# A change to a kernel

A Trainium2 kernel in raw Bass. Each change is traced through the code before it is run; then its result is given, and at the end why.

## The inputs

From the reference program:

~~~python
kernel_name = 'mk_conv_preact_d4_conv_nhwc96_e064d3'
~~~

The reference program's inputs, by name, type and shape:

~~~text
x: float32 [8, 64, 64, 96]
L0_conv_in_proj_w: float32 [384, 96]
L0_conv_conv_w: float32 [192, 1, 3, 3]
L0_conv_conv_b: float32 [192]
L0_conv_x_proj_w: float32 [4, 48, 192]
L0_conv_dt_proj_w: float32 [4, 192, 16]
L0_conv_dt_proj_b: float32 [4, 192]
L0_conv_A_logs: float32 [768, 16]
L0_conv_Ds: float32 [768]
L0_conv_ln_gamma: float32 [192]
L0_conv_ln_beta: float32 [192]
L0_conv_out_proj_w: float32 [96, 192]
L1_conv_in_proj_w: float32 [384, 96]
L1_conv_conv_w: float32 [192, 1, 3, 3]
L1_conv_conv_b: float32 [192]
L1_conv_x_proj_weight: float32 [4, 38, 192]
L1_conv_dt_projs_weight: float32 [4, 192, 6]
L1_conv_dt_projs_bias: float32 [4, 192]
L1_conv_A_logs: float32 [768, 16]
L1_conv_Ds: float32 [768]
L1_conv_out_norm_w: float32 [192]
L1_conv_out_norm_b: float32 [192]
L1_conv_out_proj_w: float32 [96, 192]
L2_conv_in_proj_w: float32 [384, 96]
L2_conv_conv_w: float32 [192, 1, 3, 3]
L2_conv_conv_b: float32 [192]
L2_conv_x_proj_w: float32 [4, 38, 192]
L2_conv_dt_projs_w: float32 [4, 192, 6]
L2_conv_dt_projs_b: float32 [4, 192]
L2_conv_A_logs: float32 [4, 192, 16]
L2_conv_Ds: float32 [4, 192]
L2_conv_ln_g: float32 [192]
L2_conv_ln_b: float32 [192]
L2_conv_out_proj_w: float32 [96, 192]
L3_conv_W_in: float32 [384, 96]
L3_conv_conv_w: float32 [192, 3]
L3_conv_conv_b: float32 [192]
L3_conv_W_x: float32 [38, 192]
L3_conv_W_dt: float32 [192, 6]
L3_conv_b_dt: float32 [192]
L3_conv_A_log: float32 [192, 16]
L3_conv_D: float32 [192]
L3_conv_W_out: float32 [96, 192]
~~~

## The kernel

This version passes the check below. Parts that the changes do not touch are left out, as marked.

~~~python
from contextlib import ExitStack
import numpy as np
import concourse.bass as bass
from concourse import mybir
F32 = mybir.dt.float32
BF16 = mybir.dt.bfloat16
ALU = mybir.AluOpType
ACT = mybir.ActivationFunctionType
P = 128
NBATCH, SIDE, DM = 8, 64, 96
L = SIDE * SIDE
DI = 2 * DM
NS = 16
RMAX = 16
PAIRS = NBATCH // 2
TILES = 3
BANK = 512
BANKS_L = L // BANK
ROWS_PER_BANK = BANK // SIDE
CH = 1024
HALVES = CH // BANK
NCH = L // CH
PAD = SIDE + 2
GN_EPS = LN_EPS = 1e-5
KINDS = ["cross", "snake", "cross", "causal"]
# ... lines 26 to 33 stand in the diff
    if kind != "snake":
        return [(slice(0, SIDE), natural[:, a:b, :])]
    lo, hi = SIDE - 1 - a, SIDE - 1 - b
    flipped = natural[:, lo:(hi if hi >= 0 else None):-1, 1::2]
    return [(slice(0, None, 2), natural[:, a:b, 0::2]), (slice(1, None, 2), flipped)]
def column_order(kind, image):
    if kind != "snake":
        return [(slice(0, SIDE), image.rearrange("p h w -> p w h"))]
    return [(slice(0, None, 2), image[:, 0::2, :].rearrange("p h w -> p w h")),
            (slice(1, None, 2), image[:, 1::2, ::-1].rearrange("p h w -> p w h"))]
def stage_semaphores(nc, ctx, names):
    return {n: ctx.enter_context(nc.semaphore(n)) for n in names.split()}
def clear(nc, sem):
    for s in sem.values():
        nc.sync.sem_clear(s)
    nc.all_engine_barrier()
def to_channels_stage(nc, T, x_in, x_t):
    names = ("tokens_in transposed copied tokens_used stored")
    blocks = L // P
    with ExitStack() as ctx:
        sem = stage_semaphores(nc, ctx, names)
        tokens = ctx.enter_context(nc.sbuf_tensor("tokens", [P, blocks, DM], F32))
        chan = ctx.enter_context(nc.sbuf_tensor("chan", [DM, L], F32))
        ps = ctx.enter_context(nc.psum_tensor("ps_t", [P, 2, BANK], F32))
        with nc.Block() as block:
            @block.sync
            def _(sp):
                with sp.Fori(0, NBATCH) as b:
# ... lines 62 to 67 left out
            def _(pe):
                pe.sem_inc(sem["tokens_used"], 1)
                with pe.Fori(0, NBATCH) as b:
                    pe.wait_ge(sem["tokens_in"], b * 16 + 16)
                    for c in range(BANKS_L):
                        pe.wait_ge(sem["copied"], b * BANKS_L + (c + 1))
                        for j in range(4):
                            mm = pe.transpose(ps[0:DM, c % 2, j * P:(j + 1) * P], tokens[:, 4 * c + j, :],
                                              T["ident"][:, :])
                            if j == 3:
                                mm.then_inc(sem["transposed"], 1)
                    pe.wait_ge(sem["transposed"], b * BANKS_L + BANKS_L)
                    pe.sem_inc(sem["tokens_used"], 1)
            @block.scalar
            def _(act):
                act.sem_inc(sem["copied"], 2)
                act.sem_inc(sem["stored"], 16)
# ... lines 85 to 91 left out
def setup_stage(nc, T, W, layers, neg_a):
    names = ("logs_in exp_done neg_done stored")
    with ExitStack() as ctx:
        sem = stage_semaphores(nc, ctx, names)
        cols = [DIRS[KINDS[n]] * TILES * NS for n in layers]
        logs = [ctx.enter_context(nc.sbuf_tensor(f"logs{n}", [P, c], F32)) for n, c in zip(layers, cols)]
        with nc.Block() as block:
            @block.sync
            def _(sp):
# ... lines 101 to 108 left out
            def _(act):
# ... lines 110 to 113 left out
            def _(dve):
# ... lines 115 to 118 left out
def expand_stage(nc, kind, T, W, x_t, useq, zgate):
    K = DIRS[kind]
# ... lines 121 to 127 left out
    with ExitStack() as ctx:
        sem = stage_semaphores(nc, ctx, names)
        def sb(name, shape, dt=F32):
            return ctx.enter_context(nc.sbuf_tensor(name + W["tag"], shape, dt))
# ... lines 132 to 142 left out
        ps = ctx.enter_context(nc.psum_tensor("ps_e" + W["tag"], [P, 4, BANK], F32))
# ... lines 144 to 151 left out
        with nc.Block() as block:
            @block.sync
            def _(sp):
# ... lines 155 to 178 left out
            def _(pe):
                pe.wait_ge(sem["w_in"], 48)
                with pe.Fori(0, PAIRS) as p:
# ... lines 182 to 189 left out
                    for t in range(TILES):
                        for which in range(2):
                            for c in range(BANKS_L):
                                cols = slice(c * BANK, (c + 1) * BANK)
                                pe.wait_ge(sem["ps_free"], p * PER + (m + 1))
                                o = which * DI
                                if t != 1:
                                    mm = pe.matmul(ps[:, m % 4, :], win[:, o:o + P], xn[:, t // 2, cols],
                                                   start=True, stop=True)
                                else:
                                    for b in range(2):
                                        mm = pe.matmul(ps[64 * b:64 * b + 64, m % 4, :], win[:, o + P:o + DI],
# ... lines 202 to 207 left out
            def _(act):
# ... lines 209 to 214 left out
                with act.Fori(0, PAIRS) as p:
# ... lines 216 to 222 left out
                    def take(t, which):
                        nonlocal m
                        for c in range(BANKS_L):
# ... lines 226 to 234 left out
                            else:
# ... lines 236 to 238 left out
                                dst = zb[:].rearrange("p (h w) -> p h w", w=SIDE)
# ... lines 240 to 242 left out
                                else:
                                    lo = SIDE - 1 - a
                                    hi = lo - ROWS_PER_BANK
# ... lines 246 to 253 left out
                    def first_sequence(t):
# ... lines 255 to 257 left out
                        dst = us[0][:].rearrange("p (h w) -> p h w", w=SIDE)
# ... lines 259 to 272 left out
            def _(dve):
# ... lines 274 to 278 left out
                with dve.Fori(0, PAIRS) as p:
# ... lines 280 to 290 left out
                    dve.tensor_tensor(dev[:], mv[:, :, 0], gmean[:], ALU.subtract).then_inc(sem["small"], 1)
                    dve.wait_ge(sem["small"], p * 5 + 2)
                    dve.tensor_tensor(dev[:], dev[:], dev[:], ALU.mult).then_inc(sem["small"], 1)
                    dve.wait_ge(sem["small"], p * 5 + 3)
                    dve.tensor_tensor(var[:], dev[:], mv[:, :, 1], ALU.add).then_inc(sem["centred"], 1)
                    dve.wait_ge(sem["group_ps"], p * 2 + 2)
                    dve.tensor_scalar(rstd[:], psg[0:DM, 2:4], GN_EPS, None, ALU.add).then_inc(sem["small"], 1)
# ... lines 298 to 300 left out
                    dve.scalar_tensor_tensor(out=nbias[:], in0=gmean[:], scalar=-1.0, in1=rstd[:], op0=ALU.mult,
                                             op1=ALU.mult).then_inc(sem["scale_ready"], 1)
                    for t in range(TILES):
# ... lines 304 to 306 left out
                        for tap in range(TAPS):
# ... lines 308 to 313 left out
                            if tap == 0:
                                dve.tensor_scalar(a, src, w, None, ALU.mult).then_inc(sem["conv_step"], 1)
                            else:
                                dve.wait_ge(sem["conv_step"], p * CONVS + (t * TAPS + tap))
                                dve.scalar_tensor_tensor(out=a, in0=src, scalar=w, in1=a, op0=ALU.mult,
                                                         op1=ALU.add).then_inc(sem["conv_step"], 1)
                        dve.wait_ge(sem["conv_step"], p * CONVS + (t + 1) * TAPS)
                        dve.sem_inc(sem["conv_free"], 1)
            @block.gpsimd
            def _(pool):
                if K == 1:
                    return
                with pool.Fori(0, PAIRS) as p:
                    for t in range(TILES):
                        pool.wait_ge(sem["silu_done"], p * TILES + (t + 3))
                        r = p * (TILES * (K - 1)) + t * (K - 1)
                        pool.wait_ge(sem["seq_out"], p * (16 * K * TILES) + 16 * K * (t + 1))
                        pool.sem_inc(sem["free_seen"], 1)
                        img = us[0][:].rearrange("p (h w) -> p h w", w=SIDE)
                        col = us[1][:].rearrange("p (w h) -> p w h", h=SIDE)
                        for rows, view in column_order(kind, img):
                            ins = pool.tensor_copy(col[:, :, rows], view)
                        ins.then_inc(sem["rotated"], 1)
                        pool.tensor_copy(us[2][:], us[0][:, ::-1]).then_inc(sem["rotated"], 1)
                        pool.wait_ge(sem["rotated"], r + 1)
                        pool.sem_inc(sem["free_seen"], 1)
                        pool.tensor_copy(us[3][:], us[1][:, ::-1]).then_inc(sem["rotated"], 1)
        clear(nc, sem)
def scan_stage(nc, kind, T, W, useq, neg_a, yseq):
    K = DIRS[kind]
# ... lines 344 to 397 stand in the diff
                def load(C, j):
                    sp.dma_start(u[j][:], useq[C].rearrange("t q l -> q t l")).then_inc(sem["x_full"], 16)
                    k = C // (PAIRS * NCH)
                    sp.dma_start(wx[j][:], W["wx"][k]).then_inc(sem["x_full"], 16)
                    sp.dma_start(wdt[j][:], W["wdt"][k]).then_inc(sem["x_full"], 16)
                    sp.dma_start(bdt[j][:], W["bdt"][k]).then_inc(sem["x_full"], 16)
# ... lines 404 to 410 stand in the diff
                load(0, 0)
                sp.dma_start(pick[:], W["pick"].bitcast(BF16)).then_inc(sem["pick_in"], 16)
                stack(0, 0)
# ... lines 414 to 420 stand in the diff
                                stack(C + 1, (q + 1) % 2)
                            sp.wait_ge(sem["y_copied"], C * TILES + (t + 2))
                            j = (q * TILES + t) % 2
                            sp.dma_start(yseq[C, t], ybuf[j][:]).then_inc(sem["y_even"] if j == 0 else sem["y_odd"], 16)
                sp.wait_ge(sem["y_even"], 8 * NC * TILES + 16)
                sp.wait_ge(sem["y_odd"], 8 * NC * TILES + 32)
                sp.wait_ge(sem["x_full"], 80 * (NC + 1))
# ... lines 428 to 699 stand in the diff
                    for e in events:
# ... lines 701 to 707 stand in the diff
    K = DIRS[kind]
    norm = kind != "causal"
    assert not (last and kind == "snake")
    names = ("w_in y_in y_used first_sum paired summed dsum x_in x_free gate_in0 gate_in1 centred_full "
             "squared var_full rooted inverted normed affine gated out_full out_free out_stored x_done "
             "x_stored")
    with ExitStack() as ctx:
        sem = stage_semaphores(nc, ctx, names)
        def sb(name, shape, dt=F32):
            return ctx.enter_context(nc.sbuf_tensor(name + W["tag"], shape, dt))
        yb = [sb(f"yb{k}", [P, L]) for k in range(K)]
        ub = sb("ub", [P, L])
        total = sb("total", [P, TILES, L])
        xr = sb("xr", [DM, 2, L])
# ... lines 722 to 726 left out
        zc = [sb(f"zc{j}", [P, TILES, BANK]) for j in range(2)]
        sq = sb("sq", [P, TILES, BANK])
        root = sb("root", [P, TILES, BANK])
        tn = sb("tn", [P, TILES, BANK])
        ob = sb("ob", [P, 2, 4, DM])
        cent = ctx.enter_context(nc.psum_tensor("cent" + W["tag"], [P, TILES, BANK], F32))
        varp = ctx.enter_context(nc.psum_tensor("varp" + W["tag"], [P, TILES, BANK], F32))
        outp = ctx.enter_context(nc.psum_tensor("outp" + W["tag"], [P, 2, BANK], F32))
        y_v = yseq.rearrange("(k p c) t q l -> k p c t q l", p=PAIRS, c=NCH)
        u_v = useq.rearrange("(k p c) t q l -> k p c t q l", p=PAIRS, c=NCH)
# ... lines 737 to 739 left out
        def store_tokens(sp, p, c):
            sp.wait_ge(sem["x_done"], p * NB + (c + 1))
            for b in range(2):
                sp.dma_start(out[p * 2 + b, c * BANK:(c + 1) * BANK, :].rearrange("(j q) d -> q j d", q=P),
                             ob[:, b]).then_inc(sem["out_stored"], 16)
        def residual(dve, p, c):
# ... lines 746 to 750 left out
            for b in range(2):
# ... lines 752 to 754 left out
                for cols, view in first_order(kind, img, (a, a + ROWS_PER_BANK)):
                    ins = dve.tensor_tensor(view, view, src[:, :, cols], ALU.add)
            ins.then_inc(sem["x_done"], 1)
        with nc.Block() as block:
            @block.sync
            def _(sp):
                for dst, name in ((wo, "wo"), (ds, "ds"), (lng, "lng"), (lnb, "lnb"), (centre_by, "centre"),
                                  (average_by, "average")):
                    sp.dma_start(dst[:], W[name]).then_inc(sem["w_in"], 16)
# ... lines 764 to 774 left out
                        sp.wait_ge(sem["gated"], p * NB + (c + 1))
# ... lines 776 to 791 left out
            def _(pe):
                def mix(dst, src_of, mats, ready_inc):
                    for d in range(TILES):
                        for n, s in enumerate(MATES[d]):
                            mm = pe.matmul(dst[:, d, :], mats[:, s, d, :], src_of(s), start=(n == 0),
# ... lines 797 to 801 left out
                def project(p, c):
                    pe.wait_ge(sem["gated"], p * NB + (c + 3))
# ... lines 804 to 807 left out
                    for b in range(2):
                        half = slice(64 * b, 64 * b + 64)
                        if not last:
                            pe.matmul(outp[0:DM, b, :], wo[:, 2 * b * DM:(2 * b + 1) * DM], tn[:, 2 * b, :],
                                      start=True, stop=False)
                            mm = pe.matmul(outp[0:DM, b, :], wo[half, DM:2 * DM], tn[half, 1, :],
                                           start=False, stop=True)
                        else:
                            for j in range(4):
# ... lines 817 to 821 left out
                                mm = pe.matmul(o, xr[:, b, c * BANK + j * P:c * BANK + (j + 1) * P],
# ... lines 823 to 841 left out
            def _(act):
# ... lines 843 to 850 left out
                            act.activation(root[:], varp[:], ACT.Sqrt, bias=T["eps"][:, 0:1]).then_inc(sem["rooted"], 1)
# ... lines 852 to 863 left out
            def _(dve):
# ... lines 865 to 874 left out
                with dve.Fori(0, PAIRS) as p:
                    dve.wait_ge(sem["gated"], p * NB + 2)
                    for t in range(TILES):
# ... lines 878 to 880 left out
                        def add(view, acc_view, i, done=False):
# ... lines 882 to 911 left out
            def _(pool):
                pool.sem_inc(sem["gated"], 2)
# ... lines 914 to 932 left out
                        pool.tensor_tensor(tn[:], src, zc[c % 2][:], ALU.mult).then_inc(sem["gated"], 1)
        clear(nc, sem)
def build(nc, args, out, layers=(0, 1, 2, 3)):
# ... lines 936 to 945 left out
    with ExitStack() as ctx:
        T = {}
        for name, shape, dt in (("ident", [P, P], F32), ("group", [DM, DM], F32),
                                ("eps", [P, 1], F32), ("zeros", [P, TILES * NS], F32)):
            T[name] = ctx.enter_context(nc.sbuf_tensor(f"t_{name}", shape, dt))
        loaded = ctx.enter_context(nc.semaphore("tables_in"))
        filled = ctx.enter_context(nc.semaphore("tables_filled"))
        with nc.Block() as block:
            @block.sync
            def _(sp):
# ... lines 956 to 959 left out
            def _(dve):
# ... lines 961 to 973 left out
def constants():
# ... lines 975 to 979 left out
    one = 0x3F80
    pick = np.zeros((3, 2, NS, TILES, NS, P), np.uint16)
# ... lines 982 to 992 left out
def layer_arrays(n, w):
    K = DIRS[KINDS[n]]
    xp, dt, db, al, dsk = w["xp"], w["dt"], w["db"], w["al"], w["ds"]
    R = dt.shape[2]
    wx = np.zeros((K, P, TILES, 96), np.float32)
    wdt = np.zeros((K, 32, TILES, P), np.float32)
# ... lines 999 to 1050 left out
~~~

## The check

Each version is built for the chip and then run in the instruction-level simulator with its race detector on. The run must end, and the outputs must be finite and agree with the reference within bounds. A version can fail by a data race, a semaphore race, a deadlock, NaN or inf, wrong values, a read of memory that it has not written, or a refusal by the build. The simulator fills memory that was never written with NaN and refuses most reads of bytes that still belong to an earlier tile.

## Change 1, to the kernel above

~~~diff
--- before.py
+++ after.py
@@ -26,8 +26,11 @@
 DIRS = {"cross": 4, "snake": 4, "causal": 1}
 STEPS = TILES * NS
 LAST_USE = (2, 1, 3)
-LAG, C_LAG = 4, 3
-XDBL_AFTER, DELTA_AFTER = 2, 6
+LAG, C_LAG, AHEAD, RING = 6, 4, 2, 3
+XDBL_AFTER = [(0, 11), (1, 1)]
+DELTA_AFTER = [(1, 7), (1, 12), (2, 3)]
+LOGS_AT = (2, 8)
+FINISH_AT = 10
 STORE_AT = 1
 def first_order(kind, natural, rows=(0, SIDE)):
     a, b = rows
@@ -344,54 +347,53 @@
     G = K * PAIRS
     NC = G * NCH
     BODY_CHUNKS = 2
-    BS = BODY_CHUNKS * STEPS
-    BT = BODY_CHUNKS * TILES
     events = []
     for q in range(BODY_CHUNKS):
         for t in range(TILES):
             for n in range(NS):
                 events.append(("step", q, t, n))
-                if t == TILES - 1 and n == XDBL_AFTER:
-                    events.append(("xdbl", q + 1, 0, 0))
-                if n == DELTA_AFTER:
-                    events.append(("delta", q + (t + 1) // TILES, (t + 1) % TILES, 0))
+                if (t, n) in XDBL_AFTER:
+                    events.append(("xdbl", q + 1, XDBL_AFTER.index((t, n)), 0))
+                if (t, n) in DELTA_AFTER:
+                    events.append(("delta", q + 1, DELTA_AFTER.index((t, n)), 0))
     NE = len(events)
+    EC = NE // BODY_CHUNKS
+    PRE = HALVES + TILES
+    step_at = [v for v, e in enumerate(events) if e[0] == "step"]
+    BS = len(step_at)
     def step_of(e):
         return e[1] * STEPS + e[2] * NS + e[3]
-    names = ("pick_in x_full b_full c_full b_multiplied c_copied decay_ready h_ready state_saved "
-             "state_zeroed gated reduced delta_full raw_ready clamped exp_ready log_ready softplus_step "
+    def projections_after(s):
+        return range(step_at[s] + 1, step_at[s + 1]) if s + 1 < len(step_at) else ()
+    def ahead(s, k, C0):
+        v = step_at[(s + k) % BS]
+        return events[v], C0 + BODY_CHUNKS * ((s + k) // BS), v
+    names = ("pick_in x_full slot_full c_full b_multiplied c_copied decay_ready h_ready state_saved "
+             "state_zeroed gated reduced raw_ready clamped exp_ready log_ready excess_step final_step "
              "delta_ready du_ready split_hi dts_ready rest_ready split_mid split_lo stacked y_copied "
              "y_even y_odd zeroed")
     with ExitStack() as ctx:
         sem = stage_semaphores(nc, ctx, names)
         def sb(name, shape, dt=F32):
             return ctx.enter_context(nc.sbuf_tensor(name + W["tag"], shape, dt))
+        def ring(name, n, shape=(P, CH), dt=F32):
+            return [sb(f"{name}{j}", list(shape), dt) for j in range(n)]
         pick = sb("pick", [96, TILES, NS, P], BF16)
-        u = [sb(f"u{j}", [P, TILES, CH]) for j in range(2)]
-        wx = [sb(f"wx{j}", [P, TILES, 96]) for j in range(2)]
-        wdt = [sb(f"wdt{j}", [32, TILES, P]) for j in range(2)]
-        bdt = [sb(f"bdt{j}", [P, TILES]) for j in range(2)]
-        na = [sb(f"na{j}", [P, TILES * NS]) for j in range(2)]
-        bc = [sb(f"bc{j}", [96, 2, CH], BF16) for j in range(2)]
+        u, wx, wdt = ring("u", 2, (P, TILES, CH)), ring("wx", 2, (P, TILES, 96)), ring("wdt", 2, (32, TILES, P))
+        bdt, na, bc = ring("bdt", 2, (P, TILES)), ring("na", 2, (P, TILES * NS)), ring("bc", 2, (96, 2, CH), BF16)
         hi, mid, lo = (sb(n, [64, CH], BF16) for n in ("hi", "mid", "lo"))
         rest = sb("rest", [64, CH])
-        dts = [sb(f"dts{j}", [32, CH]) for j in range(2)]
-        raw, clamp, ex, ln, one = (sb(n, [P, CH]) for n in ("raw", "clamp", "ex", "ln", "one"))
-        delta = [sb(f"delta{j}", [P, CH]) for j in range(2)]
-        du = [sb(f"du{j}", [P, CH]) for j in range(2)]
-        decay = [sb(f"decay{j}", [P, CH]) for j in range(2)]
-        dbu = [sb(f"dbu{j}", [P, CH]) for j in range(2)]
-        h = [sb(f"h{j}", [P, CH]) for j in range(3)]
-        csb = [sb(f"csb{j}", [P, CH]) for j in range(2)]
-        gh = [sb(f"gh{j}", [P, CH]) for j in range(2)]
+        dts = ring("dts", 2, (32, CH))
+        raw, ex, one = ring("raw", TILES), ring("ex", TILES), ring("one", TILES)
+        delta, du, ybuf = ring("delta", 2), ring("du", 2), ring("ybuf", 2)
+        decay, dbu, h, csb, gh = (ring(n, RING) for n in ("decay", "dbu", "h", "csb", "gh"))
         state = sb("state", [P, TILES * NS])
-        nothing = sb("nothing", [P, 1])
-        ybuf = [sb(f"ybuf{j}", [P, CH]) for j in range(2)]
         slot = [ctx.enter_context(nc.psum_tensor(f"slot{j}" + W["tag"], [P, CH], F32)) for j in range(2)]
         psc = ctx.enter_context(nc.psum_tensor("psc" + W["tag"], [P, CH], F32))
         psy = ctx.enter_context(nc.psum_tensor("psy" + W["tag"], [P, CH], F32))
-        def halves():
-            return [slice(a * BANK, (a + 1) * BANK) for a in range(HALVES)]
+        HALF = [slice(a * BANK, (a + 1) * BANK) for a in range(HALVES)]
+        def slot_of(v):
+            return slot[(v + PRE) % 2]
         with nc.Block() as block:
             @block.sync
             def _(sp):
@@ -404,7 +406,7 @@
                     sp.dma_start(na[j][:], neg_a[k]).then_inc(sem["x_full"], 16)
                 def stack(C, j):
                     for n, (part, ready) in enumerate([(hi, sem["split_hi"]), (mid, sem["split_mid"]), (lo, sem["split_lo"])]):
-                        sp.wait_ge(ready, C + 1)
+                        sp.wait_ge(ready, C * HALVES + HALVES)
                         for s in range(2):
                             sp.dma_start(bc[j][32 * n:32 * n + 32, s, :], part[32 * s:32 * s + 32, :])\
                                 .then_inc(sem["stacked"], 16)
@@ -414,7 +416,7 @@
                 with sp.Fori(0, NC // BODY_CHUNKS) as i:
                     for q in range(BODY_CHUNKS):
                         C = i * BODY_CHUNKS + q
-                        sp.wait_ge(sem["h_ready"], C * STEPS + 2)
+                        sp.wait_ge(sem["h_ready"], C * STEPS + RING)
                         load((C + 1) % NC, (q + 1) % 2)
                         for t in range(TILES):
                             if t == TILES - 1:
@@ -428,272 +430,280 @@
                 sp.wait_ge(sem["stacked"], 96 * (NC + 1))
             @block.tensor
             def _(pe):
-                def x_dbl(C, j, slot_j):
-                    pe.wait_ge(sem["x_full"], C * 80 + 80)
-                    for cols in halves():
-                        for t in range(TILES):
-                            mm = pe.matmul(slot[slot_j][0:96, cols], wx[j][:, t, :], u[j][:, t, cols],
-                                           start=(t == 0), stop=(t == TILES - 1))
-                    mm.then_inc(sem["b_full"], 1)
                 def wait_released(e, C0):
-                    kind_, q, t, n = e
-                    if kind_ == "step":
+                    what, q, t, n = e
+                    if what == "step":
                         pe.wait_ge(sem["b_multiplied"], C0 * STEPS + (step_of(e) + 1))
-                    elif kind_ == "delta":
+                    elif what == "delta":
                         pe.wait_ge(sem["raw_ready"], C0 * TILES + (q * TILES + t + 1))
                     else:
-                        pe.wait_ge(sem["dts_ready"], C0 + (q + 1))
-                        pe.wait_ge(sem["rest_ready"], C0 + (q + 1))
-                def issue(e, C0, v):
-                    kind_, q, t, n = e
-                    if kind_ == "xdbl":
-                        x_dbl(C0 + q, q % 2, v % 2)
-                    elif kind_ == "delta":
-                        pe.wait_ge(sem["dts_ready"], C0 + (q + 1))
-                        for cols in halves():
-                            mm = pe.matmul(slot[v % 2][:, cols], wdt[q % 2][:, t, :], dts[q % 2][:, cols],
+                        pe.wait_ge(sem["dts_ready"], C0 * HALVES + (q * HALVES + t + 1))
+                        pe.wait_ge(sem["rest_ready"], C0 * HALVES + (q * HALVES + t + 1))
+                def fill(e, C0, v):
+                    what, q, t, n = e
+                    dst = slot_of(v)
+                    if what == "xdbl":
+                        pe.wait_ge(sem["x_full"], C0 * 80 + 80 * (q + 1))
+                        for s in range(TILES):
+                            mm = pe.matmul(dst[0:96, HALF[t]], wx[q % 2][:, s, :], u[q % 2][:, s, HALF[t]],
+                                           start=(s == 0), stop=(s == TILES - 1))
+                    elif what == "delta":
+                        pe.wait_ge(sem["dts_ready"], C0 * HALVES + HALVES * (q + 1))
+                        for cols in HALF:
+                            mm = pe.matmul(dst[:, cols], wdt[q % 2][:, t, :], dts[q % 2][:, cols],
                                            start=True, stop=True)
-                        mm.then_inc(sem["b_full"], 1)
                     else:
                         if t == 0 and n == 0:
                             pe.wait_ge(sem["stacked"], C0 * 96 + 96 * (q + 1))
-                        for cols in halves():
-                            mm = pe.matmul(slot[v % 2][:, cols], pick[:, t, n, :], bc[q % 2][:, 0, cols],
+                        for cols in HALF:
+                            mm = pe.matmul(dst[:, cols], pick[:, t, n, :], bc[q % 2][:, 0, cols],
                                            start=True, stop=True)
-                        mm.then_inc(sem["b_full"], 1)
+                    mm.then_inc(sem["slot_full"], 1)
                 def broadcast_c(e, C0):
-                    kind_, q, t, n = e
-                    if kind_ != "step":
-                        return
+                    what, q, t, n = e
                     pe.wait_ge(sem["c_copied"], C0 * STEPS + (step_of(e) + 1))
-                    for cols in halves():
+                    for cols in HALF:
                         mm = pe.matmul(psc[:, cols], pick[:, t, n, :], bc[q % 2][:, 1, cols],
                                        start=True, stop=True)
                     mm.then_inc(sem["c_full"], 1)
                 def reduce(e, C0):
-                    kind_, q, t, n = e
-                    if kind_ != "step":
-                        return
-                    S = C0 * STEPS + step_of(e)
-                    pe.wait_ge(sem["gated"], S + 4)
+                    what, q, t, n = e
+                    s = step_of(e)
+                    pe.wait_ge(sem["gated"], C0 * STEPS + (s + 1 + RING))
                     if n == 0:
                         pe.wait_ge(sem["y_copied"], C0 * TILES + (q * TILES + t + 1))
-                    for cols in halves():
-                        mm = pe.matmul(psy[:, cols], T["ident"][:, :], gh[step_of(e) % 2][:, cols],
+                    for cols in HALF:
+                        mm = pe.matmul(psy[:, cols], T["ident"][:, :], gh[s % RING][:, cols],
                                        start=(n == 0), stop=(n == NS - 1), skip_group_check=True)
                     mm.then_inc(sem["reduced"], 1)
                 pe.wait_ge(sem["zeroed"], 1)
-                for cols in halves():
+                for cols in HALF:
                     mm = pe.matmul(psy[:, cols], T["ident"][:, :], gh[0][:, cols], start=True, stop=True)
-                mm.then_inc(sem["reduced"], 2)
-                issue(("xdbl", 0, 0, 0), 0, 0)
-                issue(("delta", 0, 0, 0), 0, 1)
+                mm.then_inc(sem["reduced"], RING)
+                pre = [("xdbl", 0, a, 0) for a in range(HALVES)] + [("delta", 0, t, 0) for t in range(TILES)]
+                first = pre + events[:LAG]
                 pe.wait_ge(sem["pick_in"], 16)
-                for v in range(LAG):
-                    if v < 2:
-                        wait_released([("xdbl", 0, 0, 0), ("delta", 0, 0, 0)][v], 0)
-                    else:
-                        wait_released(events[v - 2], 0)
-                    issue(events[v], 0, v)
-                    if v < C_LAG:
-                        broadcast_c(events[v], 0)
-                with pe.Fori(0, G * NCH // BODY_CHUNKS) as i:
+                for j, e in enumerate(first):
+                    if j >= 2:
+                        wait_released(first[j - 2], 0)
+                    fill(e, 0, j - PRE)
+                    if PRE <= j < PRE + C_LAG:
+                        broadcast_c(e, 0)
+                with pe.Fori(0, NC // BODY_CHUNKS) as i:
                     C0 = i * BODY_CHUNKS
-                    for v in range(NE):
-                        reduce(events[v], C0)
-                        w = v + C_LAG
-                        broadcast_c(events[w % NE], C0 + BODY_CHUNKS * (w // NE))
+                    for v, e in enumerate(events):
+                        if e[0] == "step":
+                            reduce(e, C0)
+                            c, Cc, _ = ahead(step_of(e), C_LAG, C0)
+                            broadcast_c(c, Cc)
                         w = v + LAG
-                        prev = events[(w - 2) % NE]
-                        wait_released(prev, C0 + BODY_CHUNKS * ((w - 2) // NE))
-                        issue(events[w % NE], C0 + BODY_CHUNKS * (w // NE), w)
+                        wait_released(events[(w - 2) % NE], C0 + BODY_CHUNKS * ((w - 2) // NE))
+                        fill(events[w % NE], C0 + BODY_CHUNKS * (w // NE), w)
             @block.vector
             def _(dve):
                 def multiply(e, C0, v):
-                    _, q, t, n = e
+                    what, q, t, n = e
                     s = step_of(e)
-                    S = C0 * STEPS + s
                     T_ = q * TILES + t
-                    dve.wait_ge(sem["b_full"], C0 * (NE // BODY_CHUNKS) + (v + 3))
+                    dve.wait_ge(sem["slot_full"], C0 * EC + (v + 1 + PRE))
                     if n == 0:
                         dve.wait_ge(sem["du_ready"], C0 * TILES + (T_ + 1))
-                    dve.wait_ge(sem["h_ready"], S + 1)
-                    dve.tensor_tensor(dbu[s % 2][:], du[T_ % 2][:], slot[v % 2][:], ALU.mult)\
+                    dve.wait_ge(sem["h_ready"], C0 * STEPS + (s + 1))
+                    dve.tensor_tensor(dbu[s % RING][:], du[T_ % 2][:], slot_of(v)[:], ALU.mult)\
                         .then_inc(sem["b_multiplied"], 1)
                 def scan(e, C0, g):
-                    _, q, t, n = e
+                    what, q, t, n = e
                     s = step_of(e)
-                    S = C0 * STEPS + s
-                    dve.wait_ge(sem["decay_ready"], S + 1)
-                    dve.wait_ge(sem["b_multiplied"], S + 1)
-                    dve.wait_ge(sem["gated"], S + 1)
-                    dve.wait_ge(sem["state_saved"], S + 1)
+                    S = C0 * STEPS
+                    dve.wait_ge(sem["decay_ready"], S + (s + 1))
+                    dve.wait_ge(sem["b_multiplied"], S + (s + 1))
+                    dve.wait_ge(sem["gated"], S + (s + 1))
+                    dve.wait_ge(sem["state_saved"], S + (s + 1))
                     if q == 0 and t == 0 and n == 0:
                         dve.wait_ge(sem["state_zeroed"], g + 1)
                     k = t * NS + n
-                    dve.tensor_tensor_scan(h[s % 3][:], decay[s % 2][:], dbu[s % 2][:], state[:, k:k + 1],
+                    dve.tensor_tensor_scan(h[s % RING][:], decay[s % RING][:], dbu[s % RING][:], state[:, k:k + 1],
                                            ALU.mult, ALU.add).then_inc(sem["h_ready"], 1)
-                def remainder(C, v):
-                    dve.wait_ge(sem["split_hi"], C + 1)
-                    dve.tensor_tensor(rest[:], slot[v % 2][0:64, :], hi[:], ALU.subtract).then_inc(sem["rest_ready"], 1)
-                def last_part(C):
-                    dve.wait_ge(sem["split_mid"], C + 1)
-                    dve.tensor_tensor(lo[:], rest[:], mid[:], ALU.subtract).then_inc(sem["split_lo"], 1)
-                def clamp_raw(TT):
+                def remainder(H0, a, v):
+                    dve.wait_ge(sem["split_hi"], H0 + 1)
+                    dve.tensor_tensor(rest[:, HALF[a]], slot_of(v)[0:64, HALF[a]], hi[:, HALF[a]], ALU.subtract)\
+                        .then_inc(sem["rest_ready"], 1)
+                def last_part(H0, a):
+                    dve.wait_ge(sem["split_mid"], H0 + 1)
+                    dve.tensor_tensor(lo[:, HALF[a]], rest[:, HALF[a]], mid[:, HALF[a]], ALU.subtract)\
+                        .then_inc(sem["split_lo"], 1)
+                def clamp(TT, t):
                     dve.wait_ge(sem["raw_ready"], TT + 1)
-                    dve.tensor_scalar(clamp[:], raw[:], 30.0, None, ALU.min).then_inc(sem["clamped"], 1)
+                    dve.tensor_scalar(ex[t][:], raw[t][:], 30.0, None, ALU.min).then_inc(sem["clamped"], 1)
+                def one_plus(TT, t):
+                    dve.wait_ge(sem["exp_ready"], TT + 1)
+                    dve.tensor_scalar(one[t][:], ex[t][:], 1.0, 1.0, ALU.min, ALU.add).then_inc(sem["excess_step"], 1)
+                def rounded(TT, t):
+                    dve.wait_ge(sem["excess_step"], TT * 2 + 1)
+                    dve.scalar_tensor_tensor(out=one[t][:], in0=one[t][:], scalar=1.0, in1=ex[t][:],
+                                             op0=ALU.subtract, op1=ALU.subtract).then_inc(sem["excess_step"], 1)
+                def log_corrected(TT, t):
+                    dve.wait_ge(sem["log_ready"], TT + 1)
+                    dve.wait_ge(sem["excess_step"], TT * 2 + 2)
+                    dve.scalar_tensor_tensor(out=one[t][:], in0=one[t][:], scalar=-1.2e-7, in1=ex[t][:],
+                                             op0=ALU.max, op1=ALU.subtract).then_inc(sem["final_step"], 1)
                 def softplus(TT, T_):
-                    dve.wait_ge(sem["exp_ready"], TT + 1)
-                    dve.tensor_scalar(one[:], ex[:], 1.0, 1.0, ALU.min, ALU.add).then_inc(sem["softplus_step"], 1)
-                    dve.wait_ge(sem["softplus_step"], TT * 3 + 1)
-                    dve.scalar_tensor_tensor(out=one[:], in0=one[:], scalar=1.0, in1=ex[:], op0=ALU.subtract,
-                                             op1=ALU.subtract).then_inc(sem["softplus_step"], 1)
-                    dve.wait_ge(sem["softplus_step"], TT * 3 + 2)
-                    dve.wait_ge(sem["log_ready"], TT + 1)
-                    dve.scalar_tensor_tensor(out=one[:], in0=one[:], scalar=-1.2e-7, in1=ln[:], op0=ALU.max,
-                                             op1=ALU.subtract).then_inc(sem["softplus_step"], 1)
-                    dve.wait_ge(sem["softplus_step"], TT * 3 + 3)
-                    dve.scalar_tensor_tensor(out=delta[T_ % 2][:], in0=one[:], scalar=-1.0, in1=raw[:],
+                    t = T_ % TILES
+                    dve.wait_ge(sem["final_step"], TT + 1)
+                    dve.scalar_tensor_tensor(out=delta[T_ % 2][:], in0=one[t][:], scalar=-1.0, in1=raw[t][:],
                                              op0=ALU.mult, op1=ALU.max).then_inc(sem["delta_ready"], 1)
-                dve.sem_inc(sem["h_ready"], 2)
+                dve.sem_inc(sem["h_ready"], RING)
                 dve.memset(gh[0][:], 0.0).then_inc(sem["zeroed"], 1)
-                remainder(0, 0)
-                last_part(0)
-                clamp_raw(0)
+                for a in range(HALVES):
+                    remainder(a, a, a - PRE)
+                    last_part(a, a)
+                for t in range(TILES):
+                    clamp(t, t)
+                    one_plus(t, t)
+                    rounded(t, t)
+                log_corrected(0, 0)
                 softplus(0, 0)
-                multiply(events[0], 0, 0)
+                for k in range(AHEAD):
+                    multiply(events[step_at[k]], 0, step_at[k])
                 per_g = NCH // BODY_CHUNKS
                 with dve.Fori(0, G) as g:
                     with dve.Fori(0, per_g) as half:
                         C0 = (g * per_g + half) * BODY_CHUNKS
-                        for v, e in enumerate(events):
-                            if e[0] == "xdbl":
-                                remainder(C0 + e[1], v)
-                                continue
-                            if e[0] == "delta":
-                                clamp_raw(C0 * TILES + (e[1] * TILES + e[2]))
-                                continue
-                            _, q, t, n = e
-                            w = v + 1
-                            while events[w % NE][0] != "step":
-                                w += 1
-                            multiply(events[w % NE], C0 + BODY_CHUNKS * (w // NE), w % NE)
+                        for s, v in enumerate(step_at):
+                            e = events[v]
+                            what, q, t, n = e
+                            multiply(*ahead(s, AHEAD, C0))
+                            for w in projections_after(s + AHEAD - 1):
+                                if events[w][0] == "xdbl":
+                                    remainder(C0 * HALVES + (events[w][1] * HALVES + events[w][2]), events[w][2], w)
                             scan(e, C0, g)
-                            if t == TILES - 1 and n == XDBL_AFTER + 2:
-                                last_part(C0 + (q + 1))
-                            if n == DELTA_AFTER + 3:
-                                T_ = q * TILES + t + 1
+                            for w in projections_after(s):
+                                if events[w][0] == "delta":
+                                    clamp(C0 * TILES + (events[w][1] * TILES + events[w][2]), events[w][2])
+                            for a in range(HALVES):
+                                if (t, n - 2) == XDBL_AFTER[a]:
+                                    last_part(C0 * HALVES + ((q + 1) * HALVES + a), a)
+                            for d in range(TILES):
+                                if (t, n - 2) == DELTA_AFTER[d]:
+                                    one_plus(C0 * TILES + ((q + 1) * TILES + d), d)
+                                if (t, n - 3) == DELTA_AFTER[d]:
+                                    rounded(C0 * TILES + ((q + 1) * TILES + d), d)
+                            T_ = q * TILES + t + 1
+                            if n == FINISH_AT:
+                                log_corrected(C0 * TILES + T_, T_ % TILES)
+                            if n == FINISH_AT + 1:
                                 softplus(C0 * TILES + T_, T_)
-                dve.wait_ge(sem["b_full"], NC // BODY_CHUNKS * NE + 2 + LAG - 1)
-                dve.sem_inc(sem["b_multiplied"], 1)
+                dve.wait_ge(sem["slot_full"], NC * EC + PRE + AHEAD + 2)
+                dve.sem_inc(sem["b_multiplied"], LAG - AHEAD - 2)
             @block.scalar
             def _(act):
-                def decay_of(e, C0):
-                    _, q, t, n = e
+                def decay_of(e, C0, v):
+                    what, q, t, n = e
                     s = step_of(e)
                     if n == 0:
                         act.wait_ge(sem["delta_ready"], C0 * TILES + (q * TILES + t + 1))
                     act.wait_ge(sem["h_ready"], C0 * STEPS + (s + 1))
                     k = t * NS + n
-                    act.activation(decay[s % 2][:], delta[(q * TILES + t) % 2][:], ACT.Exp,
+                    act.activation(decay[s % RING][:], delta[(q * TILES + t) % 2][:], ACT.Exp,
                                    scale=na[q % 2][:, k:k + 1]).then_inc(sem["decay_ready"], 1)
-                def copy_c(e, C0):
+                def copy_c(e, C0, v):
                     s = step_of(e)
-                    S = C0 * STEPS + s
-                    act.wait_ge(sem["c_full"], S + 1)
-                    act.wait_ge(sem["gated"], S + 2)
-                    act.copy(csb[s % 2][:], psc[:]).then_inc(sem["c_copied"], 1)
-                def save(e, C0):
-                    s = step_of(e)
-                    k = e[2] * NS + e[3]
-                    act.wait_ge(sem["h_ready"], C0 * STEPS + (s + 3))
-                    act.copy(state[:, k:k + 1], h[s % 3][:, CH - 1:CH]).then_inc(sem["state_saved"], 1)
-                def copy_projected(C, v, j):
-                    act.wait_ge(sem["b_full"], v)
-                    act.copy(hi[:], slot[j][0:64, :]).then_inc(sem["split_hi"], 1)
-                    act.copy(dts[C[1] % 2][:], slot[j][64:96, :]).then_inc(sem["dts_ready"], 1)
-                def second_part(C):
-                    act.wait_ge(sem["rest_ready"], C + 1)
-                    act.copy(mid[:], rest[:]).then_inc(sem["split_mid"], 1)
-                def add_bias(v, j, t, par):
-                    act.wait_ge(sem["b_full"], v)
-                    act.activation(raw[:], slot[j][:], ACT.Identity, bias=bdt[par][:, t:t + 1])\
+                    act.wait_ge(sem["c_full"], C0 * STEPS + (s + 1))
+                    act.wait_ge(sem["gated"], C0 * STEPS + (s + 1))
+                    act.copy(csb[s % RING][:], psc[:]).then_inc(sem["c_copied"], 1)
+                def save(s, C0):
+                    k = s % STEPS
+                    act.wait_ge(sem["h_ready"], C0 * STEPS + (s + 1 + RING))
+                    act.copy(state[:, k:k + 1], h[s % RING][:, CH - 1:CH]).then_inc(sem["state_saved"], 1)
+                def copy_projected(C0, q, a, v):
+                    act.wait_ge(sem["slot_full"], C0 * EC + (v + 1 + PRE))
+                    act.copy(hi[:, HALF[a]], slot_of(v)[0:64, HALF[a]]).then_inc(sem["split_hi"], 1)
+                    act.copy(dts[q % 2][:, HALF[a]], slot_of(v)[64:96, HALF[a]]).then_inc(sem["dts_ready"], 1)
+                def second_part(H0, a):
+                    act.wait_ge(sem["rest_ready"], H0 + 1)
+                    act.copy(mid[:, HALF[a]], rest[:, HALF[a]]).then_inc(sem["split_mid"], 1)
+                def add_bias(C0, q, t, v):
+                    act.wait_ge(sem["slot_full"], C0 * EC + (v + 1 + PRE))
+                    act.activation(raw[t][:], slot_of(v)[:], ACT.Identity, bias=bdt[q % 2][:, t:t + 1])\
                         .then_inc(sem["raw_ready"], 1)
-                def exp_log(TT):
+                def exponential(TT, t):
                     act.wait_ge(sem["clamped"], TT + 1)
-                    act.activation(ex[:], clamp[:], ACT.Exp).then_inc(sem["exp_ready"], 1)
-                    act.wait_ge(sem["exp_ready"], TT + 1)
-                    act.activation(ln[:], ex[:], ACT.Ln, bias=1.0).then_inc(sem["log_ready"], 1)
+                    act.activation(ex[t][:], ex[t][:], ACT.Exp).then_inc(sem["exp_ready"], 1)
+                def logarithm(TT, t):
+                    act.wait_ge(sem["excess_step"], TT * 2 + 2)
+                    act.activation(ex[t][:], ex[t][:], ACT.Ln, bias=1.0).then_inc(sem["log_ready"], 1)
                 def copy_y(C0, T_):
                     j = (T_ + 1) % 2
-                    act.wait_ge(sem["reduced"], C0 * STEPS + (T_ * NS + 2))
+                    act.wait_ge(sem["reduced"], C0 * STEPS + (T_ * NS + RING))
                     stores = sem["y_even"] if j == 0 else sem["y_odd"]
                     act.wait_ge(stores, C0 * (8 * TILES) + (8 * T_ + (8 if j == 0 else 16)))
                     act.copy(ybuf[j][:], psy[:]).then_inc(sem["y_copied"], 1)
                 act.sem_inc(sem["c_copied"], 1)
-                act.sem_inc(sem["state_saved"], 3)
+                act.sem_inc(sem["state_saved"], RING)
                 act.sem_inc(sem["y_even"], 16)
                 act.sem_inc(sem["y_odd"], 32)
-                copy_projected((0, 0), 1, 0)
-                second_part(0)
-                add_bias(2, 1, 0, 0)
-                exp_log(0)
-                decay_of(events[0], 0)
+                for a in range(HALVES):
+                    copy_projected(0, 0, a, a - PRE)
+                    second_part(a, a)
+                for t in range(TILES):
+                    add_bias(0, 0, t, HALVES + t - PRE)
+                    exponential(t, t)
+                for t in range(TILES):
+                    logarithm(t, t)
+                for k in range(AHEAD):
+                    decay_of(events[step_at[k]], 0, 0)
+                copy_c(events[0], 0, 0)
                 per_g = NCH // BODY_CHUNKS
                 with act.Fori(0, G) as g:
-                    act.wait_ge(sem["h_ready"], g * (NCH * STEPS) + 2)
-                    act.wait_ge(sem["state_saved"], g * (NCH * STEPS) + 3)
+                    act.wait_ge(sem["h_ready"], g * (NCH * STEPS) + RING)
+                    act.wait_ge(sem["state_saved"], g * (NCH * STEPS) + RING)
                     act.copy(state[:], T["zeros"][:, 0:TILES * NS]).then_inc(sem["state_zeroed"], 1)
                     with act.Fori(0, per_g) as half:
                         C0 = (g * per_g + half) * BODY_CHUNKS
-                        act.activation(nothing[:], T["eps"][:], ACT.Ln)
-                        for v, e in enumerate(events):
-                            full = C0 * (NE // BODY_CHUNKS) + (v + 3)
-                            if e[0] == "xdbl":
-                                copy_projected((C0 + e[1], e[1]), full, v % 2)
-                                continue
-                            if e[0] == "delta":
-                                add_bias(full, v % 2, e[2], e[1] % 2)
-                                continue
-                            _, q, t, n = e
-                            w = v + 1
-                            while events[w % NE][0] != "step":
-                                w += 1
-                            decay_of(events[w % NE], C0 + BODY_CHUNKS * (w // NE))
-                            copy_c(e, C0)
-                            if step_of(e) > 0:
-                                u_ = v - 1
-                                while events[u_][0] != "step":
-                                    u_ -= 1
-                                save(events[u_], C0)
+                        for s, v in enumerate(step_at):
+                            what, q, t, n = events[v]
+                            for w in projections_after(s + AHEAD - 1):
+                                if events[w][0] == "xdbl":
+                                    copy_projected(C0, events[w][1], events[w][2], w)
+                                else:
+                                    add_bias(C0, events[w][1], events[w][2], w)
+                            copy_c(*ahead(s, 1, C0))
+                            decay_of(*ahead(s, AHEAD, C0))
+                            if s > 0:
+                                save(s - 1, C0)
                             if n == STORE_AT:
-                                T_ = q * TILES + t
-                                copy_y(C0, T_)
-                            if t == TILES - 1 and n == XDBL_AFTER + 1:
-                                second_part(C0 + (q + 1))
-                            if n == DELTA_AFTER + 1:
-                                exp_log(C0 * TILES + (q * TILES + t + 1))
-                        save(events[NE - 1], C0)
-                act.wait_ge(sem["c_full"], NC * STEPS + 1)
-                act.wait_ge(sem["gated"], NC * STEPS + 3)
-                act.sem_inc(sem["c_copied"], C_LAG - 1)
+                                copy_y(C0, q * TILES + t)
+                            for a in range(HALVES):
+                                if (t, n - 1) == XDBL_AFTER[a]:
+                                    second_part(C0 * HALVES + ((q + 1) * HALVES + a), a)
+                            for d in range(TILES):
+                                if (t, n - 1) == DELTA_AFTER[d]:
+                                    exponential(C0 * TILES + ((q + 1) * TILES + d), d)
+                            if (t, n) == LOGS_AT:
+                                for d in range(TILES):
+                                    logarithm(C0 * TILES + ((q + 1) * TILES + d), d)
+                        save(BS - 1, C0)
+                act.wait_ge(sem["c_full"], NC * STEPS + 2)
+                act.wait_ge(sem["gated"], NC * STEPS + RING)
+                act.sem_inc(sem["c_copied"], C_LAG - 2)
                 copy_y(NC, 0)
             @block.gpsimd
             def _(pool):
                 def gate(e, C0):
                     s = step_of(e)
-                    S = C0 * STEPS + s
-                    pool.wait_ge(sem["h_ready"], S + 3)
-                    pool.wait_ge(sem["c_copied"], S + 2)
-                    pool.wait_ge(sem["reduced"], S + 1)
-                    pool.tensor_tensor(gh[s % 2][:], h[s % 3][:], csb[s % 2][:], ALU.mult).then_inc(sem["gated"], 1)
+                    S = C0 * STEPS
+                    pool.wait_ge(sem["h_ready"], S + (s + 1 + RING))
+                    pool.wait_ge(sem["c_copied"], S + (s + 2))
+                    pool.wait_ge(sem["reduced"], S + (s + 1))
+                    pool.tensor_tensor(gh[s % RING][:], h[s % RING][:], csb[s % RING][:], ALU.mult)\
+                        .then_inc(sem["gated"], 1)
                 def delta_u(C0, T_):
                     q, t = T_ // TILES, T_ % TILES
                     pool.wait_ge(sem["delta_ready"], C0 * TILES + (T_ + 1))
-                    pool.wait_ge(sem["x_full"], (C0 + q) * 80 + 80)
+                    pool.wait_ge(sem["x_full"], C0 * 80 + 80 * (q + 1))
                     pool.tensor_tensor(du[T_ % 2][:], delta[T_ % 2][:], u[q % 2][:, t, :], ALU.mult)\
                         .then_inc(sem["du_ready"], 1)
-                pool.sem_inc(sem["gated"], 3)
+                pool.sem_inc(sem["gated"], RING)
                 delta_u(0, 0)
                 with pool.Fori(0, NC // BODY_CHUNKS) as i:
                     C0 = i * BODY_CHUNKS
@@ -701,7 +711,7 @@
                         if e[0] != "step":
                             continue
                         gate(e, C0)
-                        if e[3] == DELTA_AFTER + 4:
+                        if e[3] == FINISH_AT + 2:
                             delta_u(C0, e[1] * TILES + e[2] + 1)
         clear(nc, sem)
 def merge_stage(nc, kind, T, W, useq, yseq, zgate, x_t, out, last):
~~~

### Trace

1. Hunks in order.
 - Constants: LAG 6, C_LAG 4, AHEAD 2, RING 3, plus event positions XDBL_AFTER, DELTA_AFTER, LOGS_AT and FINISH_AT.
 - Allocation: `decay, dbu, h, csb, gh` in rings of 3; `raw, ex, one` by tile; `clamp, ln, nothing` gone; `slot_full` replaces `b_full`; `softplus_step` becomes `excess_step`/`final_step`.
 - sync: `stack` waits for two halves; `load` waits `C * STEPS + RING`.
 - tensor: half-width xdbl events, prelude of 5 fills, `slot_of`.
 - vector: multiply two steps ahead; remainder, clamp and softplus cut into pieces.
 - scalar: decay two ahead, C copy one ahead, logs batched.
 - gpsimd: ring 3, `delta_u` at n=12.

2. Space per partition:
 - pick 12288, u 24576, wx 2304, wdt 3072, bdt 24, na 384, bc 8192, hi/mid/lo 6144, rest 4096, dts 8192.
 - raw/ex/one 36864, delta/du/ybuf 24576, the five rings 61440, state 192.
 - Sum 192344; the tables add 1092, giving 193436 bytes. The Trainium skill gives about 208 KiB usable, 212992 bytes. PSUM is 2+2+2+2 = 8 banks exactly.

3. Events: 48 steps + 2 xdbl + 3 delta = 53 a chunk, so NE=106 and EC=53. Fill j of the prelude has v=j-5 and uses `slot[(v + PRE) % 2]` = j%2; its count is v+6. NE is even, so unwrapped w=111 and wrapped 5 name the same slot. `C0 * EC + (v + 1 + PRE)` matches in both readers.

4. Can the prelude stall? j=10 waits for `first[8]`, event 3: `b_multiplied` 4, while DVE multiplies only steps 0 and 1 before its loop. In the loop s=0 does multiply(2) and scan(0), and s=1 does multiply(3), which needs `h_ready` 4 = 3 + scan 0. Scan 0 needs `gated` 1 and `state_saved` 1 (both preset 3), decay 0 and the zeroing. Broadcast 1 needs `c_copied` 2 from `copy_c(events[0], 0, 0)`; broadcasts 2 and 3 need copies 1 and 2, made in ACT's s=0 and s=1. Copy 2 needs only `gated` 3. Nothing waits on the PE loop. `reduce(0)` needs `y_copied` 1, made at ACT s=1 with `reduced` 3 preset by the dummy matmul.

5. Ring reuse at step s. decay and dbu wait `h_ready` s+1, meaning scan s-3 ended. h waits `gated` s+1 and `state_saved` s+1, so gate and save s-3 ended. csb waits `gated` s+1. gh waits `reduced` s+1, so reduce s-3 ended. Each preset is 3, matching the ring. The single psc is guarded by `c_copied` s+1, which is copy s-1 done.

6. Can the wrapped multiply block an xdbl? Take P after (0,11), s=11. At s=10 DVE first does multiply(12), whose fill is P+1 and waits for release of step 11, multiplied at s=9. Then `remainder` waits `split_hi`, made by ACT at its s=10 before `copy_c(11)`. Fill P+2 waits `dts_ready` and `rest_ready`. No circle. For P after (1,1), copy_y at s=17 needs reduce 15; PE at 14 must first see P released, which ACT and DVE do at s=16. It closes.

7. Both ACT and DVE read the xdbl slot. hi is read before `split_hi`, and the remainder waits for it; the dts copy reads partitions 64:96 while DVE reads 0:64. The Trainium skill's PSUM page says different 32-partition quadrants of a bank do not collide.

8. Halves: `rest_ready`, `split_*` and `dts_ready` step by two per chunk. For q+1=2 at C0=0, half 1, the index is 5 and the wait 6; six were issued including the prelude. Delta waits `HALVES * (q + 1)` = 6, so both dts halves exist. `stack` waits `C * HALVES + HALVES`. Overwriting hi, mid or lo under the stacking DMA: the next xdbl fill lies behind PE's `stacked` wait for step 0, and the split writers wait on that fill.

9. bc reuse: does stack(C+1) overwrite bytes chunk C-1's C broadcasts still read? SP has passed `y_copied` C*3+3 at t=1, which follows the reductions of all of C-1. Safe. `load(C+1)` waits for all scans of C-1, whose inputs came from the u, wx, wdt, bdt and na being replaced. Its `x_full` increments cannot cover chunk C's: those were consumed before C-1 ended, and for C=0 `stack(0, 0)` stands ahead.

10. Softplus buffers. raw[0], raw[1], raw[2] are rewritten by ACT at (1,6), (1,11), (2,2). Their old values were consumed by softplus at the previous chunk's (2,11), then (0,11) and (1,11), and ACT's decay waits on later scans carry the order. ex[2] is clamped at (2,3) after `log_corrected` at (1,10); one[2] is rewritten at (2,5).

11. In-place chain: Exp follows `clamped`; `rounded` waits TT*2+1; Ln waits TT*2+2, so it cannot destroy ex under `rounded`. d=0,1,2 run at (1,9),(1,10); (1,14),(1,15); (2,5),(2,6), so counts stay in order. Logs at ACT (2,8) precede `log_corrected` at (2,10). The arithmetic is unchanged: negating residue minus ln gives the corrected ln, and the maximum with raw follows.

12. delta and du: softplus at n=11 overwrites delta of T-2, whose decays and du are finished. `delta_u` follows gate 12, and `multiply` needs it at n=14. Gate 12 needs scan 12 and reduce 9, so DVE does not block itself. T_=6 reads u[0] after `x_full` C0*80+240, chunk C0+2. Correct.

13. State: save s-1 waits `h_ready` s+3, that scan's end. At a new g, ACT waits all 192 scans and saves before zeroing; DVE waits `state_zeroed`. The two decays and one C copy already issued ahead need no state.

14. Tail. PE's last release asks NC*48+4; DVE has made NC*48+2 and adds LAG-AHEAD-2 = 2. It first waits `slot_full` NC*53+9, i.e. fill 3 beyond, which itself needed both multiplies, so the bare increment cannot overtake them. `c_copied`: 1 + NC*48 + 1, plus 2, is the +4 that broadcast 3 beyond asks. ACT's wait `NC * STEPS + 2` is broadcast 1 beyond, which already saw the last copy. `copy_y(NC, 0)` then waits NC*48+3.

15. Names and signatures: `ahead` returns (event, C0, v), fitting `multiply`, `copy_c` and `decay_of`. No printed use of `clamp[:]`, `ln`, `nothing`, BT or `halves()` remains. `HALF` and `slot_of` exist before their readers.

16. Weighing: no fault was found. The riskiest new access is the in-place Ln over ex[t], closed by `act.wait_ge(sem["excess_step"], TT * 2 + 2)`; next is the deeper PE lead, closed by the counts of steps 4, 6 and 14. The version is expected to pass.

Verdict before the run: it passes the check (chance of passing: 88 in 100).

### Result

The version passed the check.

## Why change 1 passed

A near version deadlocked:

~~~text
DeadlockException: Deadlock detected!
simulate(): machine quiescent with 9 timeline(s) still parked — deadlock:
  Core 0: DVE waits for PE, PE waits for DVE.
  The program has branches, so an instruction said to be still to come may never run.
  Core 0: DVE is stuck at I-4077 (EventSemaphore): slot_full (Sem137) is 3401 and must be >= 3402. PE I-1530 (Matmult, kernel.py:459) adds 1 on each pass of its loop, and PE is stuck in that loop at I-2666; 105 more instructions would add to it.
  Core 0: PE is stuck at I-2666 (Matmult, kernel.py:459): b_multiplied (Sem139) is 3074 and must be >= 3075. DVE I-4077 (EventSemaphore) would add 1, but DVE is stuck at it.
[cut]
~~~

From that version to this one:

~~~diff
--- before.py
+++ after.py
@@ -594,6 +594,6 @@
                             if n == FINISH_AT + 1:
                                 softplus(C0 * TILES + T_, T_)
-                dve.wait_ge(sem["slot_full"], NC * EC + PRE + LAG - 1)
-                dve.sem_inc(sem["b_multiplied"], 1)
+                dve.wait_ge(sem["slot_full"], NC * EC + PRE + AHEAD + 2)
+                dve.sem_inc(sem["b_multiplied"], LAG - AHEAD - 2)
             @block.scalar
             def _(act):
~~~

The easiest place to break is the end of the vector queue. PE fills six events ahead, the multiplies run only two ahead, so PE's last release waits outrun them. With NC = 64, PE makes 11 + 3392 = 3403 fills. Fill 3402 asks `b_multiplied` 3075 and fill 3403 asks 3076, while the multiplies end at 3072 + 2 = 3074.

Two lines supply the rest: `dve.wait_ge(sem["slot_full"], NC * EC + PRE + AHEAD + 2)`, which is 3401, and `dve.sem_inc(sem["b_multiplied"], LAG - AHEAD - 2)`, which adds 2. Fill 3401 needs only 3074, so the wait is always reachable.

The near version waited for `NC * EC + PRE + LAG - 1` = 3402. Its message shows the circle: `slot_full` is 3401 and must be 3402, and `b_multiplied` is 3074 and must be 3075. Its single increment would also fall one short of 3076 (not run separately). The rule comes from the code: a closing wait may ask only for fills that the increments already made permit, and the closing increment must cover every wait left. Elsewhere, presets of RING on `h_ready`, `gated`, `state_saved` and `reduced` match the three-deep buffers.

On a chip. No chip run of this version is shown, and a pass in the simulator leaves that open.

The trace in hindsight. The forecast was right. Step 14 decided it: last demand NC*48+4, supply NC*48+2, and an added 2 behind a wait for `slot_full` NC*53+9. With NC = 64 these are 3076, 3074 and 3401, and the near run's values agree with the last two.

Step 4 has false words: "Copy 2 needs only `gated` 3". `copy_c` also waits `c_full` 3, met by broadcast 2, which the prelude issues, so its conclusion stands.

The other recounted numbers hold, among them 192344 bytes, EC = 53 and `reduce` 15 for the copy at s=17. The pass settles the doubts of steps 4 and 6 about start-up and the split projections for the simulator. Step 16 ranked the in-place Ln above the tail, where the near version actually failed.

To carry over. When a software-pipelined producer's lead grows beyond its consumer's, recount the tail after the loop: each closing wait must be reachable with the increments already made, and the closing increment must cover the producer's last demand minus the consumer's total.
